# A change to a kernel

A Trainium2 kernel in raw Bass. Each change is traced through the code before it is run; then its result is given, and at the end why.

## The reference

~~~python
import numpy as np
import jax
import jax.numpy as jnp
def _softmax(x, axis=-1):
    return jax.nn.softmax(x, axis=axis)
def _gelu(x):
    return jax.nn.gelu(x, approximate=True)
def _silu(x):
    return jax.nn.silu(x)
def _sigmoid(x):
    return jax.nn.sigmoid(x)
def _layernorm(x, axis=-1, eps=1e-05):
    m = jnp.mean(x, axis=axis, keepdims=True)
    v = jnp.var(x, axis=axis, keepdims=True)
    return (x - m) / jnp.sqrt(v + eps)
def _scatter_add(tgt, idx, src, axis=0):
    return tgt.at[idx].add(src)
def _segment_sum(src, seg, n):
    return jax.ops.segment_sum(src, seg, n)
kernel_name = 'mk_gnn_resnorm_d1_gnn_r8_10d2af'
def setup_inputs(seed: int=0):
    np.random.seed(seed)
    _w = jnp.asarray
    def _rec_inputs():
        import jax
        import jax.numpy as jnp
        _gk = jax.random.key(seed)
        x = -0.0003713 + 1 * jax.random.normal(jax.random.fold_in(_gk, 1), (6250, 256), jnp.float32)
        _s = jax.random.randint(jax.random.fold_in(_gk, 2), (100000,), 0, 6250, jnp.int32)
        _d = jax.random.randint(jax.random.fold_in(_gk, 3), (100000,), 0, 6250, jnp.int32)
        _loop = jnp.arange(6250, dtype=jnp.int32)
        src = jnp.concatenate([_s, _d, _loop])
        dst = jnp.concatenate([_d, _s, _loop])
        _o = jnp.argsort(dst, stable=True)
        src = src[_o]
        dst = dst[_o]
        edge_attr_16 = -0.000153872 + 1.00011 * jax.random.normal(jax.random.fold_in(_gk, 11), (206250, 16), jnp.float32)
        edge_attr_4 = 0.0007022 + 0.999661 * jax.random.normal(jax.random.fold_in(_gk, 12), (206250, 4), jnp.float32)
        return (x, src, dst, edge_attr_16, edge_attr_4)
    x, src, dst, edge_attr_16, edge_attr_4 = _rec_inputs()
    def _L0_gnn_setup():
        import jax, jax.numpy as jnp
        import numpy as np
        N, E, C, R, HID = (6250, 62500, 64, 16, 64)
        key = jax.random.key(seed)
        ks = jax.random.split(key, 24)
        g = lambda k, shape, s=1.0: jax.random.normal(k, shape, dtype=jnp.float32) * s
        cs = C ** (-0.5)
        inp = {'h': g(ks[0], (N, 4 * C)), 'edge_index': jax.random.randint(ks[1], (2, E), 0, N), 'edge_sh': g(ks[2], (E, 4)), 'edge_rbf': g(ks[3], (E, R)), 'W_up0': g(ks[4], (C, C), cs), 'W_up1': g(ks[5], (C, C), cs), 'M1': g(ks[6], (R, HID), R ** (-0.5)), 'M2': g(ks[7], (HID, HID), HID ** (-0.5)), 'M3': g(ks[8], (HID, HID), HID ** (-0.5)), 'M4': g(ks[9], (HID, 4 * C), HID ** (-0.5)), 'W_lin0': g(ks[10], (C, C), cs), 'W_lin1': g(ks[11], (C, C), cs), 'Wsc0': g(ks[12], (C, C), cs), 'Wsc1': g(ks[13], (C, C), cs), 'Wc0': g(ks[14], (C, 5)), 'Wc1': g(ks[15], (C, 4)), 'WB0': g(ks[16], (C, C), cs), 'WB1': g(ks[17], (C, C), cs), 'gamma0': jnp.ones((C,), jnp.float32), 'beta0': jnp.zeros((C,), jnp.float32), 'gamma1': jnp.ones((C,), jnp.float32)}
        return inp
    _L0_gnn_all = _L0_gnn_setup()
    _L0_gnn_in = {k: v for k, v in _L0_gnn_all.items() if k in ('W_up0', 'W_up1', 'M1', 'M2', 'M3', 'M4', 'W_lin0', 'W_lin1', 'Wsc0', 'Wsc1', 'Wc0', 'Wc1', 'WB0', 'WB1', 'gamma0', 'beta0', 'gamma1')}
    del _L0_gnn_all
    return {'x': x, 'src': src, 'dst': dst, 'edge_attr_16': edge_attr_16, 'edge_attr_4': edge_attr_4, 'L0_gnn_W_up0': _L0_gnn_in['W_up0'], 'L0_gnn_W_up1': _L0_gnn_in['W_up1'], 'L0_gnn_M1': _L0_gnn_in['M1'], 'L0_gnn_M2': _L0_gnn_in['M2'], 'L0_gnn_M3': _L0_gnn_in['M3'], 'L0_gnn_M4': _L0_gnn_in['M4'], 'L0_gnn_W_lin0': _L0_gnn_in['W_lin0'], 'L0_gnn_W_lin1': _L0_gnn_in['W_lin1'], 'L0_gnn_Wsc0': _L0_gnn_in['Wsc0'], 'L0_gnn_Wsc1': _L0_gnn_in['Wsc1'], 'L0_gnn_Wc0': _L0_gnn_in['Wc0'], 'L0_gnn_Wc1': _L0_gnn_in['Wc1'], 'L0_gnn_WB0': _L0_gnn_in['WB0'], 'L0_gnn_WB1': _L0_gnn_in['WB1'], 'L0_gnn_gamma0': _L0_gnn_in['gamma0'], 'L0_gnn_beta0': _L0_gnn_in['beta0'], 'L0_gnn_gamma1': _L0_gnn_in['gamma1']}
def reference(x, src, dst, edge_attr_16, edge_attr_4, L0_gnn_W_up0, L0_gnn_W_up1, L0_gnn_M1, L0_gnn_M2, L0_gnn_M3, L0_gnn_M4, L0_gnn_W_lin0, L0_gnn_W_lin1, L0_gnn_Wsc0, L0_gnn_Wsc1, L0_gnn_Wc0, L0_gnn_Wc1, L0_gnn_WB0, L0_gnn_WB1, L0_gnn_gamma0, L0_gnn_beta0, L0_gnn_gamma1):
    import jax
    import jax.numpy as jnp
    def _L0_gnn_ref(h, edge_index, edge_sh, edge_rbf, W_up0, W_up1, M1, M2, M3, M4, W_lin0, W_lin1, Wsc0, Wsc1, Wc0, Wc1, WB0, WB1, gamma0, beta0, gamma1):
        import jax, jax.numpy as jnp
        import numpy as np
        N, E, C, R, HID = (6250, 62500, 64, 16, 64)
        n = h.shape[0]
        h0 = h[:, :C]
        h1 = h[:, C:].reshape(n, C, 3)
        up0 = h0 @ W_up0
        up1 = jnp.einsum('ncx,cd->ndx', h1, W_up1)
        r = jax.nn.silu(edge_rbf @ M1)
        r = jax.nn.silu(r @ M2)
        r = jax.nn.silu(r @ M3)
        tpw = (r @ M4).reshape(-1, 4, C)
        snd, rcv = (edge_index[0], edge_index[1])
        x0 = up0[snd]
        x1 = up1[snd]
        sh0 = edge_sh[:, 0]
        sh1 = edge_sh[:, 1:]
        inv3 = 1.0 / jnp.sqrt(jnp.float32(3.0))
        m0e = tpw[:, 0] * x0 * sh0[:, None] + tpw[:, 3] * jnp.einsum('ecx,ex->ec', x1, sh1) * inv3
        m1e = tpw[:, 1][:, :, None] * x0[:, :, None] * sh1[:, None, :] + tpw[:, 2][:, :, None] * x1 * sh0[:, None, None]
        msg0 = jax.ops.segment_sum(m0e, rcv, num_segments=n)
        msg1 = jax.ops.segment_sum(m1e, rcv, num_segments=n)
        A0 = msg0 @ W_lin0
        A1 = jnp.einsum('ncx,cd->ndx', msg1, W_lin1)
        sc0 = h0 @ Wsc0
        sc1 = jnp.einsum('ncx,cd->ndx', h1, Wsc1)
        vv = jnp.sum(A1 * A1, -1)
        B0 = Wc0[:, 0] * A0 + Wc0[:, 1] * A0 * A0 + Wc0[:, 2] * vv + Wc0[:, 3] * A0 ** 3 + Wc0[:, 4] * A0 * vv
        B1 = (Wc1[:, 0] + Wc1[:, 1] * A0 + Wc1[:, 2] * A0 * A0 + Wc1[:, 3] * vv)[..., None] * A1
        o0 = B0 @ WB0 + sc0
        o1 = jnp.einsum('ncx,cd->ndx', B1, WB1) + sc1
        eps = jnp.float32(1e-05)
        mu = jnp.mean(o0, 0)
        xc = o0 - mu
        var = jnp.mean(xc * xc, 0)
        n0 = xc * jax.lax.rsqrt(var + eps) * gamma0 + beta0
        nrm1 = jnp.mean(jnp.sum(o1 * o1, -1) / 3.0, 0)
        n1 = o1 * (jax.lax.rsqrt(nrm1 + eps) * gamma1)[None, :, None]
        return jnp.concatenate([n0, n1.reshape(n, 3 * C)], -1)
    edge_index = jnp.stack([src, dst])
    x = _layernorm(x + _L0_gnn_ref(x, edge_index, edge_attr_4, edge_attr_16, L0_gnn_W_up0, L0_gnn_W_up1, L0_gnn_M1, L0_gnn_M2, L0_gnn_M3, L0_gnn_M4, L0_gnn_W_lin0, L0_gnn_W_lin1, L0_gnn_Wsc0, L0_gnn_Wsc1, L0_gnn_Wc0, L0_gnn_Wc1, L0_gnn_WB0, L0_gnn_WB1, L0_gnn_gamma0, L0_gnn_beta0, L0_gnn_gamma1), axis=-1)
    return x
_drawn_inputs = setup_inputs
def setup_inputs(seed=0):
    import zlib
    import numpy as np
    out = dict(_drawn_inputs(seed))
    spreads = {'L0_gnn_gamma0': (1.0, 0.2), 'L0_gnn_beta0': (0.0, 0.1), 'L0_gnn_gamma1': (1.0, 0.2)}
    factors = {'L0_gnn_Wsc0': 3.198}
    for name, (base, spread) in spreads.items():
        noise = np.random.default_rng([zlib.crc32(name.encode()), seed]).standard_normal(out[name].shape)
        drawn = base * np.exp(spread * noise) if base else spread * noise
        out[name] = jnp.asarray(drawn.astype(out[name].dtype))
    for name, factor in factors.items():
        out[name] = (out[name] * factor).astype(out[name].dtype)
    return out
~~~

## The kernel

This version passes the check below. Parts that the changes do not touch are left out, as marked.

~~~python
from contextlib import ExitStack
import concourse.bass as bass
from concourse import mybir
P = 128
C = 64
COMP = 4
F = COMP * C
R = 16
N = 6250
E = 206250
G = 4
U = 4
W = 32
SETCOLS = G // 2 * P
GROUPS = -(-E // (U * G * P)) * U
# ... lines 16 to 30 stand in the diff
 LIN1LO_B) = range(14)
f32 = mybir.dt.float32
f32r = mybir.dt.float32r
i32 = mybir.dt.int32
u32 = mybir.dt.uint32
ALU = mybir.AluOpType
ACT = mybir.ActivationFunctionType
X = mybir.AxisListType.X
def first(step, count=1):
# ... lines 40 to 45 stand in the diff
    ((0, 0, 0), (1, 0, 1), (0, 1, 2), (1, 1, 3), (0, 2, 2), (1, 2, 3), (0, 3, 2), (1, 3, 3)),
    ((2, 0, 0), (3, 0, 1), (2, 1, 2), (3, 1, 3),
     (2, 3, 0), (3, 3, 1), (2, 2, 2), (3, 2, 3)),
)
STARTS = SCHEDULE[0][:4]
STOPS = SCHEDULE[1][-4:]
def build(nc, x_pairs, x_sets, src, dst, sh, rbf, w, out):
    up_table = nc.dram_tensor("up_table", (NODES, F), f32, kind="Internal").ap()
    with ExitStack() as whole:
        def sb(name, shape, dt=f32, ctx=whole):
            return ctx.enter_context(nc.sbuf_tensor(name, shape, dt))
        def sem(name):
            return whole.enter_context(nc.semaphore(name))
        wts = sb("wts", [P, 14, P])
        m1d = sb("m1d", [2 * R, P])
        m4 = [sb("m4_high", [P, F], f32r), sb("m4_low", [P, F], f32r)]
        wc0 = sb("wc0", [P, 5])
        wc1 = sb("wc1", [P, 4])
# ... lines 64 to 66 left out
        ident = sb("ident", [P, P])
        pair = sb("pair", [P, P])
        eps = sb("eps", [P, 1])
        fold = sb("fold", [P, W])
        acc = sb("acc", [P, 2, ACCW])
        load_weights(nc, w, wts, m1d, m4, wc0, wc1, gamma0, beta0, gamma1, ident, pair, fold, eps, acc, sem)
        project_nodes(nc, x_pairs, wts, up_table, sem)
        with ExitStack() as edges:
            edge_phase(nc, edges, src, dst, sh, rbf, up_table, m1d, m4, wts, ident, fold, acc, sem)
        with ExitStack() as nodes:
            node_phase(nc, nodes, x_sets, wts, wc0, wc1, gamma0, beta0, gamma1, ident, pair, eps, acc, out, sem)
def load_weights(nc, w, wts, m1d, m4, wc0, wc1, gamma0, beta0, gamma1, ident, pair, fold, eps, acc, sem):
# ... lines 79 to 82 left out
    scaled = sem("m4_scaled")
    rounded = sem("m4_rounded")
    lo, hi = slice(0, C), slice(C, 2 * C)
    with nc.sbuf_tensor("m4_whole", [P, F], f32) as m4_whole, nc.Block() as block:
        @block.vector
        def _(dve):
            nc.vector.memset(wts[:, :, :], 0.0).then_inc(cleared, 1)
# ... lines 90 to 93 left out
            nc.vector.tensor_scalar(m4_whole[:, 3 * C:4 * C], m4_whole[:, 3 * C:4 * C], 3.0 ** -0.5, None,
                                    ALU.mult).then_inc(scaled, 1)
            dve.wait_ge(scaled, 1)
# ... lines 97 to 100 left out
        def _(pool):
            nc.gpsimd.memset(ident[:, :], 0.0).then_inc(pool_cleared, 1)
# ... lines 103 to 107 left out
            for n, shift in enumerate((0, C, -C)):
                nc.gpsimd.affine_select(out=pair[:, :], in_=pair[:, :], compare_op=ALU.not_equal, fill=1.0,
                                        base=shift, pattern=[[-1, P]], channel_multiplier=1).then_inc(made, 1)
# ... lines 111 to 118 left out
        def _(sp):
            sp.wait_ge(cleared, 2)
            for tile, a, b in ((UP_A, "W_up0", "W_up1"), (UP_B, "W_up1", "W_up1"), (M2D, "M2", "M2"),
                               (M3D, "M3", "M3"), (WB0D, "WB0", "WB0"), (WB1D, "WB1", "WB1"),
                               (SC0D, "Wsc0", "Wsc0"), (SC1D, "Wsc1", "Wsc1")):
                put(sp, wts[lo, tile, lo], w[a])
                put(sp, wts[hi, tile, hi], w[b])
            put(sp, m1d[0:R, lo], w["M1"])
            put(sp, m1d[R:2 * R, hi], w["M1"])
        @block.scalar
        def _(act):
# ... lines 130 to 146 left out
def project_nodes(nc, x_pairs, wts, up_table, sem):
    loaded = [sem(f"x_loaded{b}") for b in range(2)]
    stored = [sem(f"up_stored{b}") for b in range(2)]
    product = sem("up_product")
    moved = sem("up_moved")
    with ExitStack() as ctx:
        xin = ctx.enter_context(nc.sbuf_tensor("xin", [P, 2, 2, UPT * P], f32))
        up_out = ctx.enter_context(nc.sbuf_tensor("up_out", [P, 2, UPT, F], f32))
        up_ps = ctx.enter_context(nc.psum_tensor("up_ps", [P, 2, UPT + 1, F], f32))
        rows = up_table.rearrange("(n p) f -> p n f", p=P)
        block = ctx.enter_context(nc.Block())
        @block.sync
        def _(sp):
            def load(i, b):
                if not first(i):
                    sp.wait_ge(product, i * 2 + b - 1)
                sp.dma_start(xin[:, b, :, :], x_pairs[:, :, bass.ds((i * 2 + b) * (UPT * P), UPT * P)])\
                  .then_inc(loaded[b], 16)
            for b in range(2):
                load(0, b)
            with sp.Fori(1, UPCHUNKS // 2) as i:
                for b in range(2):
                    load(i, b)
        @block.tensor
        def _(pe):
            def multiply(i, b):
# ... lines 173 to 175 left out
                for t in range(UPT):
                    nc.tensor.matmul(up_ps[:, b, t, 0:P], xin[:, b, 0, t * P:(t + 1) * P],
                                     wts[:, UP_A, :], start=True, stop=True)
                    last = nc.tensor.matmul(up_ps[:, b, t, P:2 * P], xin[:, b, 1, t * P:(t + 1) * P],
                                            wts[:, UP_B, :], start=True, stop=True)
                last.then_inc(product, 1)
# ... lines 182 to 187 left out
        def _(dve):
            def step(i):
                for b in range(2):
                    if not first(i):
                        dve.wait_ge(stored[b], i * 16)
                    dve.wait_ge(product, i * 2 + b + 1)
                    nc.vector.tensor_copy(up_out[:, b, :, :], up_ps[:, b, 0:UPT, :]).then_inc(moved, 1)
            step(0)
            with dve.Fori(1, UPCHUNKS // 2) as i:
                step(i)
        @block.scalar
        def _(act):
            def step(i):
                for b in range(2):
                    act.wait_ge(moved, i * 2 + b + 1)
                    act.dma_start(rows[:, bass.ds((i * 2 + b) * UPT, UPT), :], up_out[:, b, :, :])\
                       .then_inc(stored[b], 16)
            step(0)
            with act.Fori(1, UPCHUNKS // 2) as i:
                step(i)
            for b in range(2):
                act.wait_ge(stored[b], 16 * (UPCHUNKS // 2))
def edge_phase(nc, ctx, src, dst, sh, rbf, up_table, m1d, m4, wts, ident, fold, acc, sem):
    def sb(name, shape, dt=f32):
        return ctx.enter_context(nc.sbuf_tensor(name, shape, dt))
# ... lines 213 to 218 left out
    window_prelude(nc, src, dst, sh, src_all, rel, sh_all, start_row, passes, columns, ident, sem)
# ... lines 220 to 230 left out
    radial_ps = ctx.enter_context(nc.psum_tensor("radial_ps", [P, 2, G, F], f32))
# ... lines 232 to 251 left out
    with nc.Fori(0, n_passes) as k:
        earlier = k * (16 * G * (GROUPS // U))
        with nc.Block() as block:
            @block.sync
            def _(sp):
                def load(i, b):
                    g = i * U + b
                    if not first(g, 2):
                        sp.wait_ge(mlp_product, (g - 2) * 3 + 1)
                    sp.dma_start(rbf_t[:, b % 2, :], rbf[bass.ds(g, 1), :, :].rearrange("a r c -> r (a c)"))\
                      .then_inc(rbf_loaded[b % 2], 16)
                for b in range(U):
                    load(0, b)
                with sp.Fori(1, GROUPS // U) as i:
                    for b in range(U):
                        load(i, b)
            @block.scalar
            def _(act):
                def stage(i, b):
                    nc.scalar.copy(idx[:, b, :], src_all[:, bass.ds((i * U + b) * G, G)]).then_inc(idx_staged, 1)
# ... lines 272 to 282 left out
                def move(i, b):
                    g = i * U + b
                    act.wait_ge(summed, g + 1)
                    if not first(g, 2):
                        act.wait_ge(folded, g - 1)
                    nc.scalar.activation(quarters[:, b % 2, :], sum_ps[:, b % 2, 0:F], ACT.Identity)\
                      .then_inc(moved, 1)
                def step(i, b, to_stage=True, to_hide=True):
                    if to_hide:
                        for layer in range(2):
                            hidden(*following(i, b, 2), layer)
                    if to_stage:
                        act.wait_ge(gathered[b], earlier + (i + 1) * (16 * G))
                        stage(i + 1, b)
                    if to_hide:
                        hidden(*following(i, b, 2), 2)
                    if not first(i * U + b):
                        move(*preceding(i, b))
# ... lines 301 to 331 left out
            def _(dve):
# ... lines 333 to 353 left out
                def products(i, b):
# ... lines 355 to 367 left out
                    nc.vector.tensor_tensor(
                        o[:, :, 5:8, :], rad[:, :, 3 * C:F].unsqueeze(2).broadcast_to([P, G, 3, C]),
                        vector_rows, ALU.mult).then_inc(prod_ready, 1)
                def add(i, b):
# ... lines 372 to 377 left out
                    nc.vector.tensor_tensor(window, folded_ps[:, b % 2], window, ALU.add).then_inc(added, 1)
                def step(i, b, last=False):
                    harmonics(i, b)
                    if not last:
                        low_parts(*following(i, b))
                    products(i, b)
                    if not last:
                        onehots(*following(i, b))
                    if not first(i * U + b, 2):
                        add(*preceding(i, b, 2))
# ... lines 388 to 399 left out
            def _(pe):
                def layer(i, b, n):
# ... lines 402 to 408 left out
                    weight = (m1d[:, :], wts[:, M2D, :], wts[:, M3D, :])[n]
# ... lines 410 to 412 left out
                def radial(i, b):
# ... lines 414 to 417 left out
                    for t in range(G):
                        s, c = divmod(t, G // 2)
                        for n in range(2):
                            last = nc.tensor.matmul(radial_ps[:, b % 2, t, :],
                                                    parts[:, b % 2, s, c * P:(c + 1) * P], m4[n][:, :],
                                                    start=n == 0, stop=n == 1)
                    last.then_inc(radial_ready, 1)
                def segment_sum(i, b, part):
# ... lines 426 to 430 left out
                    for tile, harmonic, quarter in SCHEDULE[part]:
# ... lines 432 to 438 left out
                        last = nc.tensor.matmul(o, shot[:, b, tile, harmonic, :], terms,
                                                start=(tile, harmonic, quarter) in STARTS,
                                                stop=(tile, harmonic, quarter) in STOPS, skip_group_check=True)
                    if part == 1:
                        last.then_inc(summed, 1)
                def folding(i, b):
                    pe.wait_ge(moved, i * U + b + 1)
                    for h in range(2):
                        last = nc.tensor.matmul(folded_ps[:, b % 2, h, :], quarters[:, b % 2, h * P:(h + 1) * P],
                                                fold[:, :], start=True, stop=True)
                    last.then_inc(folded, 1)
                def step(i, b, last=False):
                    g = i * U + b
                    for n in range(3):
                        if not last:
                            layer(*following(i, b, 2), n)
                        if n == 0:
                            radial(i, b)
                        if n == 1 and not first(g, 2):
                            folding(*preceding(i, b, 2))
                        if n and not first(g):
                            segment_sum(*preceding(i, b), n - 1)
# ... lines 461 to 476 left out
        with nc.Block() as block:
            @block.vector
            def _(dve):
                nc.vector.tensor_scalar(rel[:, :], rel[:, :], float(-W), None, ALU.add)
                nc.vector.tensor_scalar(start_row[:, :], start_row[:, :], float(W), float(N), ALU.add, ALU.min)
def window_prelude(nc, src, dst, sh, src_all, rel, sh_all, start_row, passes, columns, ident, sem):
# ... lines 483 to 487 left out
    with ExitStack() as ctx:
        dst_i = ctx.enter_context(nc.sbuf_tensor("dst_i", [P, TILES], i32))
        iota_i = ctx.enter_context(nc.sbuf_tensor("iota_i", [P, W], i32))
        low = ctx.enter_context(nc.sbuf_tensor("low", [P, GROUPS], f32))
        low_t = ctx.enter_context(nc.sbuf_tensor("low_t", [TBLOCK, 1], f32))
        low_b = ctx.enter_context(nc.sbuf_tensor("low_b", [TBLOCK, blocks, P], f32))
# ... lines 494 to 497 left out
        ps = ctx.enter_context(nc.psum_tensor("window_ps", [P, 5, 512], f32))
        block = ctx.enter_context(nc.Block())
        @block.sync
        def _(sp):
            sp.dma_start(dst_i[:, :], dst).then_inc(loaded, 16)
            sp.dma_start(src_all[:, :], src).then_inc(loaded, 16)
            sp.dma_start(sh_all[:, :, :], sh).then_inc(loaded, 16)
            sp.wait_ge(loaded, 48)
        @block.gpsimd
        def _(pool):
            nc.gpsimd.iota(iota_i[:, :], pattern=[[1, W]], base=0, channel_multiplier=0).then_inc(iota_made, 1)
        @block.tensor
        def _(pe):
            pe.wait_ge(done, 2)
            for k in range(blocks):
                last = nc.tensor.transpose(ps[0:TBLOCK, k, 0:P], low[:, k * TBLOCK:(k + 1) * TBLOCK], ident[:, :])
            last.then_inc(transposed, 1)
            pe.wait_ge(done, 2 + 2 * blocks)
            for k in range(blocks):
                last = nc.tensor.matmul(ps[:, 4, k * TBLOCK:(k + 1) * TBLOCK], low_b[:, k, :],
                                        ident[0:TBLOCK, 0:TBLOCK], start=True, stop=True)
            last.then_inc(transposed, 1)
            pe.wait_ge(done, 2 + 2 * blocks + 4)
            nc.tensor.transpose(ps[0:1, 0, 0:P], high[:, 0:1], ident[:, :]).then_inc(transposed, 1)
        @block.vector
        def _(dve):
            count = [0]
            def step(ins):
                count[0] += 1
                ins.then_inc(done, 1)
                dve.wait_ge(done, count[0])
# ... lines 529 to 541 left out
            step(nc.vector.tensor_tensor(rel3, rel3, start[:, :].unsqueeze(2).broadcast_to([P, GROUPS, G]),
                                         ALU.subtract))
# ... lines 544 to 548 left out
                                         ALU.arith_shift_right))
            step(nc.vector.tensor_scalar(passes[:, :], high_i[:, 1:2], 1.0, None, ALU.add))
def node_phase(nc, ctx, x_sets, wts, wc0, wc1, gamma0, beta0, gamma1, ident, pair, eps, acc, out, sem):
    def sb(name, shape, dt=f32):
        return ctx.enter_context(nc.sbuf_tensor(name, shape, dt))
    x_all = sb("x_all", [P, COMP, HALF])
    o_all = sb("o_all", [P, COMP, HALF])
    sums = sb("sums", [P, 2, CHUNKS])
    tot = sb("tot", [P, 4])
    stat = sb("stat", [P, 12])
    x_loaded = sem("x_sets_loaded")
    dense_phase(nc, x_sets, wts, wc0, wc1, x_all, o_all, sums, acc, x_loaded, sem)
    norm_scales(nc, gamma0, beta0, gamma1, pair, eps, o_all, sums, tot, stat, sem)
# ... lines 562 to 568 stand in the diff
    b_ready = sem("b_ready")
    o_ready = sem("o_ready")
    o_moved = sem("o_moved")
# ... lines 572 to 585 stand in the diff
            for k in range(COMP):
# ... lines 587 to 668 stand in the diff
    pe_step = sem("scale_pe")
    act_step = sem("scale_act")
    with ExitStack() as ctx:
        part = ctx.enter_context(nc.sbuf_tensor("part", [P, 4], f32))
        junk = ctx.enter_context(nc.sbuf_tensor("square_junk", [P, HALF], f32))
        ps = ctx.enter_context(nc.psum_tensor("scale_ps", [P, 512], f32))
        block = ctx.enter_context(nc.Block())
        @block.vector
        def _(dve):
            count = [0]
            def step(ins):
                count[0] += 1
                ins.then_inc(dve_step, 1)
                dve.wait_ge(dve_step, count[0])
            step(nc.vector.tensor_reduce(part[:, 0:1], sums[:, 0, :], X, ALU.add))
            step(nc.vector.tensor_reduce(part[:, 1:2], sums[:, 1, :], X, ALU.add))
            dve.wait_ge(pe_step, 1)
            step(nc.vector.tensor_scalar(stat[:, MEAN_NEG:MEAN_NEG + 1], ps[:, 0:1], -1.0 / N, None, ALU.mult))
# ... lines 687 to 691 left out
            step(nc.vector.tensor_tensor(stat[:, SCALE0:SCALE0 + 1], stat[:, T3:T3 + 1], gamma0[:, :], ALU.mult))
            step(nc.vector.tensor_tensor(stat[:, SCALE1:SCALE1 + 1], stat[:, T2:T2 + 1], gamma1[:, :], ALU.mult))
            step(nc.vector.scalar_tensor_tensor(stat[:, SHIFT0:SHIFT0 + 1], stat[:, MEAN_NEG:MEAN_NEG + 1],
                                                stat[:, SCALE0:SCALE0 + 1], beta0[:, :], ALU.mult, ALU.add))
        @block.tensor
        def _(pe):
            pe.wait_ge(dve_step, 2)
            nc.tensor.matmul(ps[:, 0:2], pair[:, :], part[:, 0:2], start=True, stop=True).then_inc(pe_step, 1)
            pe.wait_ge(act_step, 2)
            pe.wait_ge(dve_step, 4)
            nc.tensor.matmul(ps[:, 2:3], pair[:, :], part[:, 2:3], start=True, stop=True).then_inc(pe_step, 1)
        @block.scalar
        def _(act):
            act.wait_ge(dve_step, 3)
            for lo, n in ((0, HALF), (C, N - HALF)):
                nc.scalar.activation(junk[lo:lo + C, 0:n], o_all[lo:lo + C, 0, 0:n], ACT.Square,
                                     bias=stat[lo:lo + C, MEAN_NEG:MEAN_NEG + 1],
                                     accum_out=part[lo:lo + C, 2:3]).then_inc(act_step, 1)
# ... lines 710 to 799 stand in the diff
    from concourse.bass_utils import run_bass_kernel_spmd
    x, src, dst, edge_attr_16, edge_attr_4 = (np.asarray(a) for a in (x, src, dst, edge_attr_16, edge_attr_4))
    xp = np.zeros((NODES, F), x.dtype)
    xp[:N] = x
    comps = np.concatenate([xp[:, None, :C], xp[:, C:].reshape(NODES, C, 3).transpose(0, 2, 1)], 1)
    x_pairs = np.ascontiguousarray(comps.reshape(NODES, 2, 2 * C).transpose(2, 1, 0))
    x_sets = np.ascontiguousarray(comps.reshape(2, HALF, COMP, C).transpose(0, 3, 2, 1).reshape(P, COMP, HALF))
    def padded(a, fill):
        b = np.full((TILES * P, *a.shape[1:]), fill, a.dtype)
        b[:E] = a
        return b
    arrays = {
# ... lines 812 to 815 left out
        "sh": np.ascontiguousarray(padded(edge_attr_4, 0).reshape(TILES, P, COMP).transpose(1, 0, 2)),
        "rbf": np.ascontiguousarray(padded(edge_attr_16, 0).reshape(GROUPS, 2, SETCOLS, R)
# ... lines 818 to 829 left out
~~~

## The check

Each version is built for the chip and then run in the instruction-level simulator with its race detector on. The run must end, and the outputs must be finite and agree with the reference within bounds. A version can fail by a data race, a semaphore race, a deadlock, NaN or inf, wrong values, a read of memory that it has not written, or a refusal by the build. The simulator fills memory that was never written with NaN and refuses most reads of bytes that still belong to an earlier tile.

## Change 1, to the kernel above

~~~diff
--- before.py
+++ after.py
@@ -16,15 +16,16 @@
 TILES = GROUPS * G
 HALF = -(-N // (2 * P)) * P
 NODES = 2 * HALF
-CH = 320
+CH = 200
 CHUNKS = HALF // CH
 UPT = 5
 UPCHUNKS = NODES // (UPT * P)
 NTILES = HALF // P
+RING = 5
 ACCW = NODES + W
 EPS = 1e-5
 TBLOCK = 101
-assert HALF % CH == 0 and CHUNKS % 2 == 0 and UPCHUNKS % 2 == 0 and GROUPS % TBLOCK == 0
+assert HALF % CH == 0 and NTILES % RING == 0 and CHUNKS % 2 == 0 and UPCHUNKS % 2 == 0 and GROUPS % TBLOCK == 0
 LAST_FULL = (N - HALF) // P
 LAST_ROWS = N - HALF - LAST_FULL * P
 (UP_A, UP_B, M2D, M3D, WB0D, WB1D, SC0D, SC1D, LIN0_A, LIN0_B, LIN1HI_A, LIN1HI_B, LIN1LO_A,
@@ -40,6 +41,8 @@
     return isinstance(step, int) and step < count
 def following(i, b, count=1):
     return (i, b + count) if b + count < U else (i + 1, b + count - U)
+def step_at(i, b, d, unroll):
+    return i + (b + d) // unroll, (b + d) % unroll
 def preceding(i, b, count=1):
     return (i, b - count) if b >= count else (i - 1, b - count + U)
 SCHEDULE = (
@@ -562,7 +565,6 @@
     finish(nc, x_all, o_all, stat, ident, eps, out, sem)
 def dense_phase(nc, x_sets, wts, wc0, wc1, x_all, o_all, sums, acc, x_loaded, sem):
     a_ready = sem("a_ready")
-    a_read = sem("a_read")
     squares = sem("squares")
     lines = sem("lines")
     poly = sem("poly")
@@ -572,14 +574,14 @@
     with ExitStack() as ctx:
         def sb(name, shape):
             return ctx.enter_context(nc.sbuf_tensor(name, shape, f32))
-        sq = sb("sq", [P, COMP, CH])
-        line = sb("line", [P, 2, CH])
-        vv = sb("vv", [P, CH])
-        q = sb("q", [P, 2, CH])
-        basis = sb("basis", [P, COMP, CH])
-        junk = sb("junk", [P, 3, CH])
-        a_ps = ctx.enter_context(nc.psum_tensor("a_ps", [P, COMP, 512], f32))
-        o_ps = ctx.enter_context(nc.psum_tensor("o_ps", [P, COMP, 512], f32))
+        sq = sb("sq", [P, 2, COMP, CH])
+        line = sb("line", [P, 2, 2, CH])
+        vv = sb("vv", [P, 2, CH])
+        q = sb("q", [P, 2, 2, CH])
+        basis = sb("basis", [P, 2, COMP, CH])
+        junk = sb("junk", [P, 2, 3, CH])
+        a_ps = ctx.enter_context(nc.psum_tensor("a_ps", [P, 2, COMP, 256], f32))
+        o_ps = ctx.enter_context(nc.psum_tensor("o_ps", [P, 2, COMP, 256], f32))
         block = ctx.enter_context(nc.Block())
         @block.sync
         def _(sp):
@@ -587,82 +589,110 @@
                 sp.dma_start(x_all[:, k, :], x_sets[:, k, :]).then_inc(x_loaded, 16)
         @block.tensor
         def _(pe):
-            pe.wait_ge(x_loaded, 16 * COMP)
-            def step(j):
-                if not first(j):
-                    pe.wait_ge(a_read, j * 2)
+            def linear(i, b):
+                j = i * 2 + b
+                if not first(j, 2):
+                    pe.wait_ge(b_ready, j - 1)
                 for k in range(COMP):
-                    wa, wb = ((LIN0_A, LIN0_B), (LIN1HI_A, LIN1HI_B), (LIN1LO_A, LIN1LO_B),
-                              (LIN1HI_A, LIN1HI_B))[k]
-                    slot = k // 2
-                    nc.tensor.matmul(a_ps[:, k, 0:CH], wts[:, wa, :], acc[:, slot, bass.ds(j * CH, CH)],
-                                     start=True, stop=False)
-                    last = nc.tensor.matmul(a_ps[:, k, 0:CH], wts[:, wb, :],
-                                            acc[:, slot, bass.ds(j * CH + HALF, CH)], start=False, stop=True)
+                    for s in range(2):
+                        weight = ((LIN0_A, LIN0_B), (LIN1HI_A, LIN1HI_B), (LIN1LO_A, LIN1LO_B),
+                                  (LIN1HI_A, LIN1HI_B))[k][s]
+                        last = nc.tensor.matmul(a_ps[:, b, k, 0:CH], wts[:, weight, :],
+                                                acc[:, k // 2, bass.ds(j * CH + s * HALF, CH)],
+                                                start=s == 0, stop=s == 1)
                 last.then_inc(a_ready, 1)
-                if not first(j):
-                    pe.wait_ge(o_moved, j)
+            def outputs(i, b):
+                j = i * 2 + b
+                if not first(j, 2):
+                    pe.wait_ge(o_moved, j - 1)
                 for k in range(COMP):
-                    nc.tensor.matmul(o_ps[:, k, 0:CH], wts[:, SC1D if k else SC0D, :],
-                                     x_all[:, k, bass.ds(j * CH, CH)], start=True, stop=False)
+                    nc.tensor.matmul(o_ps[:, b, k, 0:CH], wts[:, SC1D if k else SC0D, :],
+                                     x_all[:, k, bass.ds(j * CH, CH)], start=True, stop=False,
+                                     skip_group_check=True)
                 pe.wait_ge(b_ready, j + 1)
                 for k in range(COMP):
-                    last = nc.tensor.matmul(o_ps[:, k, 0:CH], wts[:, WB1D if k else WB0D, :], basis[:, k, :],
-                                            start=False, stop=True)
+                    last = nc.tensor.matmul(o_ps[:, b, k, 0:CH], wts[:, WB1D if k else WB0D, :],
+                                            basis[:, b, k, :], start=False, stop=True, skip_group_check=True)
                 last.then_inc(o_ready, 1)
-            step(0)
-            with pe.Fori(1, CHUNKS) as j:
-                step(j)
+            def step(i, b, last=False):
+                if not last:
+                    linear(*step_at(i, b, 1, 2))
+                outputs(i, b)
+            linear(0, 0)
+            pe.wait_ge(x_loaded, 16 * COMP)
+            for b in range(2):
+                step(0, b)
+            with pe.Fori(1, CHUNKS // 2 - 1) as i:
+                for b in range(2):
+                    step(i, b)
+            for b in range(2):
+                step(CHUNKS // 2 - 1, b, last=b == 1)
         @block.scalar
         def _(act):
-            def step(j):
+            def read(i, b):
+                j = i * 2 + b
                 act.wait_ge(a_ready, j + 1)
-                if not first(j):
-                    act.wait_ge(b_ready, j)
-                nc.scalar.activation(sq[:, :, :], a_ps[:, :, 0:CH], ACT.Square).then_inc(squares, 1)
-                nc.scalar.activation(line[:, 0, :], a_ps[:, 0, 0:CH], ACT.Identity, bias=wc0[:, 0:1],
-                                     scale=wc0[:, 1:2])
-                nc.scalar.activation(line[:, 1, :], a_ps[:, 0, 0:CH], ACT.Identity, bias=wc1[:, 0:1],
-                                     scale=wc1[:, 1:2]).then_inc(a_read, 1)
+                if not first(j, 2):
+                    act.wait_ge(b_ready, j - 1)
+                nc.scalar.activation(sq[:, b], a_ps[:, b, :, 0:CH], ACT.Square).then_inc(squares, 1)
+                for n, wc in enumerate((wc0, wc1)):
+                    last = nc.scalar.activation(line[:, b, n, :], a_ps[:, b, 0, 0:CH], ACT.Identity,
+                                                bias=wc[:, 0:1], scale=wc[:, 1:2])
+                last.then_inc(lines, 1)
+            def move(i, b):
+                j = i * 2 + b
                 act.wait_ge(o_ready, j + 1)
-                nc.scalar.activation(o_all[:, 0, bass.ds(j * CH, CH)], o_ps[:, 0, 0:CH], ACT.Identity,
+                nc.scalar.activation(o_all[:, 0, bass.ds(j * CH, CH)], o_ps[:, b, 0, 0:CH], ACT.Identity,
                                      accum_out=sums[:, 0, bass.ds(j, 1)])
-                nc.scalar.activation(o_all[:, 1:COMP, bass.ds(j * CH, CH)], o_ps[:, 1:COMP, 0:CH], ACT.Identity)
-                if not first(j):
-                    act.wait_ge(o_moved, j)
-                nc.scalar.activation(junk[:, :, :], o_ps[:, 1:COMP, 0:CH], ACT.Square,
+                nc.scalar.activation(o_all[:, 1:COMP, bass.ds(j * CH, CH)], o_ps[:, b, 1:COMP, 0:CH], ACT.Identity)
+                if not first(j, 2):
+                    act.wait_ge(o_moved, j - 1)
+                nc.scalar.activation(junk[:, b], o_ps[:, b, 1:COMP, 0:CH], ACT.Square,
                                      accum_out=sums[:, 1, bass.ds(j, 1)]).then_inc(o_moved, 1)
-            step(0)
-            with act.Fori(1, CHUNKS) as j:
-                step(j)
+            def step(i, b, last=False):
+                if not last:
+                    read(*step_at(i, b, 1, 2))
+                move(i, b)
+            read(0, 0)
+            for b in range(2):
+                step(0, b)
+            with act.Fori(1, CHUNKS // 2 - 1) as i:
+                for b in range(2):
+                    step(i, b)
+            for b in range(2):
+                step(CHUNKS // 2 - 1, b, last=b == 1)
         @block.vector
         def _(dve):
-            def step(j):
+            def step(i, b):
+                j = i * 2 + b
                 dve.wait_ge(squares, j + 1)
-                nc.vector.tensor_tensor(vv[:, :], sq[:, 1, :], sq[:, 2, :], ALU.add).then_inc(poly, 1)
+                nc.vector.tensor_tensor(vv[:, b], sq[:, b, 1], sq[:, b, 2], ALU.add).then_inc(poly, 1)
+                dve.wait_ge(lines, j + 1)
+                if not first(j, 2):
+                    dve.wait_ge(o_ready, j - 1)
+                nc.vector.scalar_tensor_tensor(q[:, b, 0], sq[:, b, 0], wc0[:, 3:4], line[:, b, 0], ALU.mult, ALU.add)
                 dve.wait_ge(poly, j * 5 + 1)
-                nc.vector.tensor_tensor(vv[:, :], vv[:, :], sq[:, 3, :], ALU.add).then_inc(poly, 1)
-                dve.wait_ge(a_read, j * 2 + 1)
-                if not first(j):
-                    dve.wait_ge(o_ready, j)
-                nc.vector.scalar_tensor_tensor(q[:, 0, :], sq[:, 0, :], wc0[:, 3:4], line[:, 0, :], ALU.mult, ALU.add)
-                nc.vector.scalar_tensor_tensor(q[:, 1, :], sq[:, 0, :], wc1[:, 2:3], line[:, 1, :], ALU.mult, ALU.add)\
+                nc.vector.tensor_tensor(vv[:, b], vv[:, b], sq[:, b, 3], ALU.add)
+                nc.vector.scalar_tensor_tensor(q[:, b, 1], sq[:, b, 0], wc1[:, 2:3], line[:, b, 1], ALU.mult, ALU.add)\
+                  .then_inc(poly, 1)
+                dve.wait_ge(poly, j * 5 + 2)
+                nc.vector.scalar_tensor_tensor(q[:, b, 0], vv[:, b], wc0[:, 4:5], q[:, b, 0], ALU.mult, ALU.add)\
+                  .then_inc(poly, 1)
+                nc.vector.scalar_tensor_tensor(q[:, b, 1], vv[:, b], wc1[:, 3:4], q[:, b, 1], ALU.mult, ALU.add)\
                   .then_inc(poly, 1)
                 dve.wait_ge(poly, j * 5 + 3)
-                nc.vector.scalar_tensor_tensor(q[:, 0, :], vv[:, :], wc0[:, 4:5], q[:, 0, :], ALU.mult, ALU.add)
-                nc.vector.scalar_tensor_tensor(q[:, 1, :], vv[:, :], wc1[:, 3:4], q[:, 1, :], ALU.mult, ALU.add)\
-                  .then_inc(poly, 1)
+                nc.vector.tensor_tensor(q[:, b, 0], a_ps[:, b, 0, 0:CH], q[:, b, 0], ALU.mult).then_inc(poly, 1)
                 dve.wait_ge(poly, j * 5 + 4)
-                nc.vector.tensor_tensor(q[:, 0, :], a_ps[:, 0, 0:CH], q[:, 0, :], ALU.mult).then_inc(poly, 1)
-                nc.vector.tensor_tensor(basis[:, 1:COMP, :], a_ps[:, 1:COMP, 0:CH],
-                                        q[:, 1, :].unsqueeze(1).broadcast_to([P, 3, CH]), ALU.mult)\
-                  .then_inc(a_read, 1)
+                nc.vector.tensor_tensor(basis[:, b, 1:COMP, :], a_ps[:, b, 1:COMP, 0:CH],
+                                        q[:, b, 1].unsqueeze(1).broadcast_to([P, 3, CH]), ALU.mult)
                 dve.wait_ge(poly, j * 5 + 5)
-                nc.vector.scalar_tensor_tensor(basis[:, 0, :], vv[:, :], wc0[:, 2:3], q[:, 0, :], ALU.mult, ALU.add)\
+                nc.vector.scalar_tensor_tensor(basis[:, b, 0, :], vv[:, b], wc0[:, 2:3], q[:, b, 0], ALU.mult, ALU.add)\
                   .then_inc(b_ready, 1)
-            step(0)
-            with dve.Fori(1, CHUNKS) as j:
-                step(j)
+            for b in range(2):
+                step(0, b)
+            with dve.Fori(1, CHUNKS // 2) as i:
+                for b in range(2):
+                    step(i, b)
 MEAN_NEG, SCALE0, SHIFT0, SCALE1, T0, T1, T2, T3 = range(8)
 def norm_scales(nc, gamma0, beta0, gamma1, pair, eps, o_all, sums, tot, stat, sem):
     dve_step = sem("scale_dve")
@@ -710,90 +740,159 @@
             act.wait_ge(dve_step, 5)
             nc.scalar.activation(tot[:, 0:2], stat[:, T0:T0 + 2], ACT.Sqrt).then_inc(act_step, 1)
 def finish(nc, x_all, o_all, stat, ident, eps, out, sem):
-    y_made = sem("y_made")
+    y0_scaled = sem("y0_scaled")
+    y0_made = sem("y0_made")
+    y1_made = sem("y1_made")
     y_turned = sem("y_turned")
-    ln_step = sem("ln_step")
+    ln_stats = sem("ln_stats")
     ln_gate = sem("ln_gate")
+    ln_moments = sem("ln_moments")
     ln_root = sem("ln_root")
-    ln_done = sem("ln_done")
-    stored = [sem(f"out_stored{b}") for b in range(2)]
-    scaled = sem("y0_scaled")
+    ln_inverse = sem("ln_inverse")
+    ln_scales = sem("ln_scales")
+    res_made = sem("res_made")
+    stored = [sem(f"out_stored{b}") for b in range(RING)]
+    last_i = NTILES // RING - 1
     with ExitStack() as ctx:
-        y = ctx.enter_context(nc.sbuf_tensor("y", [P, COMP, P], f32))
-        st = ctx.enter_context(nc.sbuf_tensor("st", [P, 2, 6], f32))
-        mv = ctx.enter_context(nc.sbuf_tensor("mv", [P, 2, 2], f32))
-        root = ctx.enter_context(nc.sbuf_tensor("root", [P, 2], f32))
-        rstd = ctx.enter_context(nc.sbuf_tensor("rstd", [P, 2], f32))
-        res = ctx.enter_context(nc.sbuf_tensor("res", [P, 2, F], f32))
-        y_ps = ctx.enter_context(nc.psum_tensor("y_ps", [P, COMP, P], f32))
+        y = ctx.enter_context(nc.sbuf_tensor("y", [P, RING, COMP, P], f32))
+        st = ctx.enter_context(nc.sbuf_tensor("st", [P, RING, 2, 6], f32))
+        mv = ctx.enter_context(nc.sbuf_tensor("mv", [P, RING, 2, 2], f32))
+        root = ctx.enter_context(nc.sbuf_tensor("root", [P, RING, 2], f32))
+        rstd = ctx.enter_context(nc.sbuf_tensor("rstd", [P, RING, 2], f32))
+        shift = ctx.enter_context(nc.sbuf_tensor("shift", [P, RING, 2], f32))
+        res = ctx.enter_context(nc.sbuf_tensor("res", [P, RING, 2, F], f32))
+        y_ps = ctx.enter_context(nc.psum_tensor("y_ps", [P, RING, COMP, P], f32))
         block = ctx.enter_context(nc.Block())
         @block.vector
         def _(dve):
-            def step(j):
-                cols = bass.ds(j * P, P)
-                nc.vector.tensor_scalar(y[:, 0, :], o_all[:, 0, cols], stat[:, SCALE0:SCALE0 + 1],
-                                        stat[:, SHIFT0:SHIFT0 + 1], ALU.mult, ALU.add).then_inc(scaled, 1)
-                nc.vector.scalar_tensor_tensor(y[:, 1:COMP, :], o_all[:, 1:COMP, cols], stat[:, SCALE1:SCALE1 + 1],
-                                               x_all[:, 1:COMP, cols], ALU.mult, ALU.add)
-                dve.wait_ge(scaled, j + 1)
-                nc.vector.tensor_tensor(y[:, 0, :], y[:, 0, :], x_all[:, 0, cols], ALU.add).then_inc(y_made, 1)
-                dve.wait_ge(y_turned, j + 1)
+            def vectors(i, b):
+                g = i * RING + b
+                if not first(g, RING):
+                    dve.wait_ge(y_turned, g - RING + 1)
+                cols = bass.ds(g * P, P)
+                nc.vector.scalar_tensor_tensor(y[:, b, 1:COMP, :], o_all[:, 1:COMP, cols],
+                                               stat[:, SCALE1:SCALE1 + 1], x_all[:, 1:COMP, cols],
+                                               ALU.mult, ALU.add).then_inc(y1_made, 1)
+            def moments(i, b):
+                g = i * RING + b
+                dve.wait_ge(y_turned, g + 1)
                 for s in range(2):
-                    nc.vector.bn_stats(st[:, s, :], y_ps[:, :, s * C:(s + 1) * C]).then_inc(ln_step, 1)
-                dve.wait_ge(ln_step, j * 5 + 2)
+                    last = nc.vector.bn_stats(st[:, b, s, :], y_ps[:, b, :, s * C:(s + 1) * C])
+                last.then_inc(ln_stats, 1)
+                dve.wait_ge(ln_stats, g + 1)
                 dve.sem_inc(ln_gate, 1)
                 for s in range(2):
-                    nc.vector.bn_aggr(mv[:, s, :], st[:, s, :]).then_inc(ln_step, 1)
-                dve.wait_ge(ln_root, j + 1)
-                nc.vector.reciprocal(rstd[:, :], root[:, :]).then_inc(ln_step, 1)
-                dve.wait_ge(ln_step, j * 5 + 5)
-                for s in range(2):
-                    if not first(j):
-                        dve.wait_ge(stored[s], j * 16)
-                    nc.vector.tensor_scalar(res[:, s, 0:C], y_ps[:, 0, s * C:(s + 1) * C], mv[:, s, 0:1],
-                                            rstd[:, s:s + 1], ALU.subtract, ALU.mult)
-                    nc.vector.tensor_scalar(res[:, s, C:F].rearrange("p (c k) -> p k c", k=3),
-                                            y_ps[:, 1:COMP, s * C:(s + 1) * C], mv[:, s, 0:1],
-                                            rstd[:, s:s + 1], ALU.subtract, ALU.mult).then_inc(ln_done, 1)
-            step(0)
-            with dve.Fori(1, NTILES) as j:
-                step(j)
+                    last = nc.vector.bn_aggr(mv[:, b, s, :], st[:, b, s, :])
+                last.then_inc(ln_moments, 1)
+            def scales(i, b):
+                g = i * RING + b
+                dve.wait_ge(ln_root, g + 1)
+                nc.vector.reciprocal(rstd[:, b, :], root[:, b, :]).then_inc(ln_inverse, 1)
+                dve.wait_ge(ln_inverse, g + 1)
+                nc.vector.scalar_tensor_tensor(shift[:, b, :], mv[:, b, :, 0], -1.0, rstd[:, b, :],
+                                               ALU.mult, ALU.mult).then_inc(ln_scales, 1)
+            def step(i, b, ahead=True):
+                if ahead:
+                    vectors(*step_at(i, b, 2, RING))
+                moments(i, b)
+                if not first(i * RING + b):
+                    scales(*step_at(i, b, -1, RING))
+            for b in range(2):
+                vectors(0, b)
+            for b in range(RING):
+                step(0, b)
+            with dve.Fori(1, last_i) as i:
+                for b in range(RING):
+                    step(i, b)
+            for b in range(RING):
+                step(last_i, b, ahead=b + 2 < RING)
+            scales(last_i, RING - 1)
+        @block.gpsimd
+        def _(pool):
+            def scalars(i, b):
+                g = i * RING + b
+                pool.wait_ge(y0_scaled, g + 1)
+                nc.gpsimd.tensor_tensor(y[:, b, 0, :], y[:, b, 0, :], x_all[:, 0, bass.ds(g * P, P)],
+                                        ALU.add).then_inc(y0_made, 1)
+            for b in range(RING):
+                scalars(0, b)
+            with pool.Fori(1, last_i + 1) as i:
+                for b in range(RING):
+                    scalars(i, b)
         @block.scalar
         def _(act):
-            def step(j):
-                act.wait_ge(ln_step, j * 5 + 4)
-                nc.scalar.activation(root[:, :], mv[:, :, 1], ACT.Sqrt, bias=eps[:, :]).then_inc(ln_root, 1)
-            step(0)
-            with act.Fori(1, NTILES) as j:
-                step(j)
+            def scale(i, b):
+                g = i * RING + b
+                if not first(g, RING):
+                    act.wait_ge(y_turned, g - RING + 1)
+                nc.scalar.activation(y[:, b, 0, :], o_all[:, 0, bass.ds(g * P, P)], ACT.Identity,
+                                     scale=stat[:, SCALE0:SCALE0 + 1], bias=stat[:, SHIFT0:SHIFT0 + 1])\
+                  .then_inc(y0_scaled, 1)
+            def square_root(i, b):
+                act.wait_ge(ln_moments, i * RING + b + 1)
+                nc.scalar.activation(root[:, b, :], mv[:, b, :, 1], ACT.Sqrt, bias=eps[:, :]).then_inc(ln_root, 1)
+            def results(i, b):
+                g = i * RING + b
+                act.wait_ge(ln_scales, g + 1)
+                if not first(g, RING):
+                    act.wait_ge(stored[b], i * 32)
+                for s in range(2):
+                    bias, scale = shift[:, b, s:s + 1], rstd[:, b, s:s + 1]
+                    nc.scalar.activation(res[:, b, s, 0:C], y_ps[:, b, 0, s * C:(s + 1) * C], ACT.Identity,
+                                         bias=bias, scale=scale)
+                    last = nc.scalar.activation(res[:, b, s, C:F].rearrange("p (c k) -> p k c", k=3),
+                                                y_ps[:, b, 1:COMP, s * C:(s + 1) * C], ACT.Identity,
+                                                bias=bias, scale=scale)
+                last.then_inc(res_made, 1)
+            def step(i, b, ahead=True):
+                if ahead:
+                    scale(*step_at(i, b, 3, RING))
+                square_root(i, b)
+                if not first(i * RING + b):
+                    results(*step_at(i, b, -1, RING))
+            for b in range(3):
+                scale(0, b)
+            for b in range(RING):
+                step(0, b)
+            with act.Fori(1, last_i) as i:
+                for b in range(RING):
+                    step(i, b)
+            for b in range(RING):
+                step(last_i, b, ahead=b + 3 < RING)
+            results(last_i, RING - 1)
         @block.tensor
         def _(pe):
-            def step(j):
-                pe.wait_ge(y_made, j + 1)
-                if not first(j):
-                    pe.wait_ge(ln_done, j * 2)
+            def step(i, b):
+                g = i * RING + b
+                pe.wait_ge(y0_made, g + 1)
+                pe.wait_ge(y1_made, g + 1)
+                if not first(g, RING):
+                    pe.wait_ge(res_made, g - RING + 1)
                 for k in range(COMP):
-                    last = nc.tensor.transpose(y_ps[:, k, :], y[:, k, :], ident[:, :])
+                    last = nc.tensor.transpose(y_ps[:, b, k, :], y[:, b, k, :], ident[:, :])
                 last.then_inc(y_turned, 1)
-            step(0)
-            with pe.Fori(1, NTILES) as j:
-                step(j)
+            for b in range(RING):
+                step(0, b)
+            with pe.Fori(1, last_i + 1) as i:
+                for b in range(RING):
+                    step(i, b)
         @block.sync
         def _(sp):
-            def store(j, s, rows):
-                sp.wait_ge(ln_done, j * 2 + s + 1)
-                sp.dma_start(out[bass.ds(j * P + s * HALF, rows), :], res[0:rows, s, :]).then_inc(stored[s], 16)
-            with sp.Fori(0, LAST_FULL) as j:
+            def store(i, b, rows=(P, P)):
+                g = i * RING + b
+                sp.wait_ge(res_made, g + 1)
                 for s in range(2):
-                    store(j, s, P)
-            store(LAST_FULL, 0, P)
-            store(LAST_FULL, 1, LAST_ROWS)
-            for j in range(LAST_FULL + 1, NTILES):
-                store(j, 0, P)
-                sp.wait_ge(ln_done, j * 2 + 2)
-                sp.sem_inc(stored[1], 16)
-            for s in range(2):
-                sp.wait_ge(stored[s], 16 * NTILES)
+                    if rows[s]:
+                        sp.dma_start(out[bass.ds(g * P + s * HALF, rows[s]), :], res[0:rows[s], b, s, :])\
+                          .then_inc(stored[b], 16)
+            with sp.Fori(0, last_i) as i:
+                for b in range(RING):
+                    store(i, b)
+            for b in range(RING):
+                full = last_i * RING + b - LAST_FULL
+                store(last_i, b, (P, P if full < 0 else 0 if full else LAST_ROWS))
+            for b in range(RING):
+                sp.wait_ge(stored[b], 32 * last_i + (32 if last_i * RING + b <= LAST_FULL else 16))
 def kernel(x, src, dst, edge_attr_16, edge_attr_4, **weights):
     import numpy as np
     import concourse.bacc as bacc
~~~

### Trace

1. The diff in order.
 - Constants: `CH` 320 to 200, new `RING = 5`, an extended assert, new helper `step_at`.
 - `dense_phase` buffers: `sq`, `line`, `vv`, `q`, `basis`, `junk` gain a slot axis of 2; `a_ps` and `o_ps` go from `[P, COMP, 512]` to `[P, 2, COMP, 256]`; semaphore `a_read` is removed.
 - PE: `linear` runs one chunk ahead of `outputs`; waits move to `b_ready` and `o_moved` at `j - 1`; `x_loaded` is waited on after `linear(0, 0)`; `skip_group_check=True` appears on the `o_ps` matmuls.
 - ACT: `read` runs one chunk ahead of `move`; `lines` now counts.
 - DVE: polynomial reordered, five `poly` increments per chunk.
 - `finish`: five-slot `y`, `st`, `mv`, `root`, `rstd`, `shift`, `res`, `y_ps`; ACT scales and writes results, Pool adds `x_all`; new semaphores; `stored` has five entries.

2. Constants. `HALF` = 25*128 = 3200, `NODES` = 6400, `CHUNKS` = 3200/200 = 16, even. `NTILES` = 25, divisible by 5, `last_i` = 4. `LAST_FULL` = 3050//128 = 23, `LAST_ROWS` = 106. All parts of the assert that the diff touches hold.

3. Space. Dense scratch was 16 rows of 320 fp32, 20480 bytes, and becomes 32 rows of 200, 25600 bytes: growth of 5 KiB. Large neighbours are `acc` 51456, `x_all` and `o_all` 51200 each, `wts` 7168; with the small tiles the sum is near 191 thousand bytes, below about 208 KiB. PSUM: `a_ps` is 2*4*256*4 = 8192 bytes, `o_ps` the same, 16 KiB in all, exactly eight banks. In `finish`, `y_ps` is 10240 bytes, five banks. It fits.

4. Bank layout of the dense tiles. A slice `[b, k]` is 1 KiB, so a 2 KiB bank holds two of them: `k` = 0 and 1 share one, `k` = 2 and 3 the next. Before, every `k` had its own bank. Slots `b` = 0 and 1 lie in different banks.

5. Does `linear` survive that sharing? Its loop is `for k` outside, `for s` inside, with `start=s == 0, stop=s == 1`. Group `k` = 0 opens and finishes before `k` = 1 opens. The start at `k` = 1 clears only bits, not data, and nothing more is accumulated into `k` = 0. This order is safe.

6. Does `outputs` survive it? The first loop runs `matmul(o_ps[:, b, k, 0:CH], ... x_all ..., start=True, stop=False)` for all four `k`; the second adds `basis` with `start=False`. Chunk 0, `b` = 0, by hand:
 - `k` = 0 start: bits of bank A cleared, columns 0-199 written, their bits set.
 - `k` = 1 start: same bank, all four quadrants (128 output rows). The PSUM page of the Trainium skill says a first matmul clears the written-bits of the whole 2 KiB bank on the quadrants it writes. Bits of columns 0-199 are cleared again; columns 256-455 are set.
 - `k` = 2 then `k` = 3 do the same to bank B.
 - second loop, `k` = 0, `start=False`: bits of columns 0-199 are clear, so the product overwrites. The `SC0D` term is gone.
 - `k` = 1: bits set, accumulates rightly. `k` = 2 overwrites, losing `SC1D`. `k` = 3 accumulates.
 Every chunk repeats this, first and last alike, since each runs the same two loops.

7. Could something still restore the term? Nothing else writes `o_ps`; ACT `move` copies it to `o_all` as is. Does the group check stop it? `skip_group_check=True` is passed on these matmuls, so the simulator's group check is off for them. The values are finite: overwriting leaves real products, and all columns read were written.

8. Is the loss large enough? `o0` becomes `B0 @ WB0` without `h0 @ Wsc0`, with `Wsc0` scaled by 3.198; and one of three components of `o1` lacks its `sc1`. With degree about 33 and radial weights of roughly 0.2, `A0` is of order 1 to 2 and `B0` of order 10 to 20, so the missing part is some ten to twenty percent of `o0`, carried through the norm. The bounds are not printed, but an error of that size in half the components is not rounding.

9. Dense ordering. `linear(j)` waits `b_ready >= j - 1`, so DVE has finished chunk `j - 2`; DVE had itself waited on `lines`, so ACT's reads of that slot ended too. DVE reads `a_ps` after `lines >= j + 1`, after ACT's last read of the slot, so the two do not meet in a bank. `basis` is rewritten after `o_ready >= j - 1`, when chunk `j - 2`'s matmuls are done. `o_ps[b]` is rewritten after `o_moved >= j - 1`. No conflict.

10. `poly` by hand for j = 0: first `vv` add gives 1; `q[0]` follows; wait 1; `vv` add, `q[1]` gives 2; wait 2 covers both through the engine's strict FIFO; then 3 and 4; wait 3, product gives 5; wait 4, `basis[1:]`; wait 5, `basis[0]`. One incrementer only, each wait reached. For j = 15 the same plus 75.

11. Deadlock in dense? Step j on PE: `linear(j+1)` needs `b_ready >= j`, meaning chunks to `j - 1`, whose inputs came from the earlier step. ACT `read(j+1)` needs `a_ready >= j + 2`, issued before `outputs(j)`. No cycle. The last step skips the look-ahead, so chunk 16 is never touched.

12. `finish`. Slot reuse: `vectors(g)` and `scale(g)` wait `y_turned >= g - 4`, tile `g - 5` turned; PE waits `res_made >= g - 4` before rewriting `y_ps[b]`. `shift` and `rstd` for g + 5 follow `y_turned >= g + 6`, which PE gives only after `res_made >= g + 1`. `mv` is reused after `scales(g)`, itself behind ACT's `ln_root`. Pool's add has SBUF operands only and waits on `y0_scaled`. Look-ahead of 3 on ACT needs `y_turned >= g - 1` at step g, already given. These chains close.

13. Stores. Each trip puts 32 on `stored[b]`; `results` waits `i * 32` before reuse, a full count. At the tail g = 23 stores 106 rows for the second half, g = 24 none; final waits are 160 for b = 0 to 3 and 144 for b = 4, matching.

14. Weighing. Synchronisation, space and tail counts trace clean. Step 6 is certain on every chunk and every schedule: interleaved groups in one bank lose `SC0D` and the `k` = 2 `SC1D` product, with the simulator's group check disabled. The run should end with finite but wrong outputs.

Verdict before the run: it gives wrong values (chance of passing: 4 in 100).

### Result

The version gave wrong values.

~~~text
output 0 (6250, 256): relative error 5.873e-02 (under 2e-2 is asked for); farthest at (2250, 5): -0.15824279189109802 for -1.057855248451233
~~~

## Trying a fix

Step 6 found it: relative error 5.873e-02 against 2e-2 is the lost `SC0D` and `k` = 2 `SC1D` products; (2250, 5) lies in the `k` = 0 columns. The repair needs one `start` per `o_ps` bank, keeping the early `x_all` matmuls and the packed slots.

~~~diff
--- before.py
+++ after.py
@@ -608,5 +608,5 @@
                 for k in range(COMP):
                     nc.tensor.matmul(o_ps[:, b, k, 0:CH], wts[:, SC1D if k else SC0D, :],
-                                     x_all[:, k, bass.ds(j * CH, CH)], start=True, stop=False,
+                                     x_all[:, k, bass.ds(j * CH, CH)], start=k % 2 == 0, stop=False,
                                      skip_group_check=True)
                 pe.wait_ge(b_ready, j + 1)
~~~

The starts at `k` = 0 and 2 clear their banks. The matmuls at `k` = 1 and 3 find clear bits on disjoint columns, overwrite old data and set the bits, so all four `basis` products accumulate. The pair must stay in queue order, which one engine gives. Counts and space stay as they were. The remaining risk is a second numeric fault in `finish` hidden under the first; its formulas trace clean. Chance of passing: 95 in 100.

The patched version passed the check.

The run confirms that one start per bank brings the outputs within the bounds; it was not made on a chip. The patch cures the fault and gives up nothing: the `x_all` matmuls still run before the `b_ready` wait and the slots stay packed. It keeps `skip_group_check=True`, so the group check does not guard the two open groups of a bank; the order of each pair is the order in which TensorE's queue holds them. Closing each group before the next one in its bank opens would mend it too, at the cost of the early start of the `x_all` matmuls at `k` = 1 and 3.

## Why change 1 failed

The PSUM page of the Trainium skill gives the deciding rule: a first matmul clears the written-bits, not the data, of the whole 2 KiB bank on the quadrants it writes, and a later matmul without the start flag overwrites where the bit is clear. In the kernel before the change the same two-loop order was safe, because `[P, COMP, 512]` gave each `k` its own bank. By the same page, trn2 behaves likewise and raises no error, so the outputs would be wrong on a chip too.

The trace in hindsight. The forecast before the change's run was right. Step 6 decided it, with steps 4 and 7 supplying the bank sharing and the disabled check. Step 8's sizes ("ten to twenty percent of `o0`") were an estimate without a run; the measured error settles only that the loss exceeds the bound. Step 3's space total includes small tiles whose lines are partly left out. Steps 9 to 13 found no second fault, and the patched version, which differs from the failing one only in a start flag, passed, which agrees with them in the simulator.

To carry over. When PSUM slices are shrunk so that two accumulation groups fall in one 2 KiB bank and share a quadrant, check that no group still has a matmul to accumulate when the other's `start=True` matmul runs, above all where `skip_group_check=True` is added. If the groups must stay open together, on disjoint columns, one way is to give the start flag only to the first matmul issued there, provided that it writes every quadrant the others write.
